# A change to a kernel

A Trainium2 kernel in raw Bass. Each change is traced through the code before it is run; then its result is given, and at the end why.

## The inputs

From the reference program:

~~~python
kernel_name = 'mk_xattn_seq_d1_seqx_r4_ef9d15'
~~~

The reference program's inputs, by name, type and shape:

~~~text
x: float32 [4, 512, 512]
ctx_2048: float32 [4, 64, 512]
L0_xattn_ln1_scale: float32 [512]
L0_xattn_ln1_offset: float32 [512]
L0_xattn_wq1: float32 [512, 2048]
L0_xattn_bq1: float32 [2048]
L0_xattn_wk1: float32 [512, 2048]
L0_xattn_bk1: float32 [2048]
L0_xattn_wv1: float32 [512, 2048]
L0_xattn_bv1: float32 [2048]
L0_xattn_wo1: float32 [2048, 512]
L0_xattn_bo1: float32 [512]
L0_xattn_bias_k1: float32 [1, 1, 16, 128]
L0_xattn_bias_v1: float32 [1, 1, 16, 128]
L0_xattn_ln2_scale: float32 [512]
L0_xattn_ln2_offset: float32 [512]
L0_xattn_wq2: float32 [512, 2048]
L0_xattn_bq2: float32 [2048]
L0_xattn_wk2: float32 [512, 2048]
L0_xattn_bk2: float32 [2048]
L0_xattn_wv2: float32 [512, 2048]
L0_xattn_bv2: float32 [2048]
L0_xattn_wo2: float32 [2048, 512]
L0_xattn_bo2: float32 [512]
L0_xattn_bias_k2: float32 [1, 1, 16, 128]
L0_xattn_bias_v2: float32 [1, 1, 16, 128]
L0_xattn_ln_mlp_scale: float32 [512]
L0_xattn_ln_mlp_offset: float32 [512]
L0_xattn_w_fc1: float32 [512, 2048]
L0_xattn_b_fc1: float32 [2048]
L0_xattn_w_fc2: float32 [2048, 512]
L0_xattn_b_fc2: float32 [512]
~~~

## The kernel

This version passes the check below. Parts that the changes do not touch are left out, as marked.

~~~python
import concourse.bass as bass
from concourse import mybir
from contextlib import ExitStack
F32 = mybir.dt.float32
F16 = mybir.dt.float16
U32 = mybir.dt.uint32
ALU = mybir.AluOpType
ACT = mybir.ActivationFunctionType
AX = mybir.AxisListType
RMAX = bass.bass_isa.ReduceOp.max
P = 128
B, Q, S, D, H, K, F = 4, 512, 64, 512, 16, 128, 2048
LAYERS = 2
C = D // P
TPB = Q // P
T = B * TPB
HS = H * S
BS = B * S
J = H // 2
G = 2
GH = H // G
FC = F // P
BLK = 512
EPS = 1e-5
QK_SCALE = float(K) ** -0.5
TOP = 2.0 ** 14
XTOP = 2.0 ** 11
LN_MAX = 23.0
EXP_MASK = 0x7F800000
WPARTS = 4
WB = FC // WPARTS
MLP_AHEAD = 3
W1_AT, W1_OUT = 8, 6
W2_AT, W2_OUT = 2, 0
VW_BANKS = 6
V_BQ, V_BK, V_BV, V_BIASK, V_BIASV, V_LNS = 0, H, 2 * H, 3 * H, 4 * H, 5 * H
# ... lines 37 to 43 left out
def program(nc, x_d, ctx_d, w_d, vec_d, rows_d, w12_d, y_d):
    with ExitStack() as ctx:
        def sb(name, shape, dt=F32):
            return ctx.enter_context(nc.sbuf_tensor(name, shape, dt))
        def sem(name):
            return ctx.enter_context(nc.semaphore(name))
        mreg = sb("mreg", [P, H, 1024])
# ... lines 51 to 57 left out
        hT = sb("hT", [P, 2, 2 * C, P], F16)
        xh = sb("xh", [P, D])
        xs = sb("xs", [P, 2, D], F16)
        crow = sb("crow", [P, D])
        vec = sb("vec", [P, V_ALL])
        kvb = sb("kvb", [P, LAYERS, 2, H])
        bq = sb("bq", [P, H])
        ones = sb("ones", [P, 1])
        neg_half = sb("neg_half", [P, 1])
        stats = sb("stats", [P, 6])
# ... lines 68 to 73 stand in the diff
        tot = sb("tot", [P, 2, H])
        mx = sb("mx", [P, 2, H])
        mw = sb("mw", [P, FC])
        lm = sb("lm", [P, 24])
        gm = sb("gm", [P, 24])
        msc = sb("msc", [P, G, C])
        up = sb("up", [P, 8])
# ... lines 81 to 85 left out
        UP_M, UP_VW, UP_H, UP_W1, UP_W2, UP_G = 0, 2, 3, 4, 5, 6
# ... lines 87 to 90 left out
        mblk = mreg[:].rearrange("p h (u n) -> p (h u) n", u=2)
        mblk16 = mreg[:].rearrange("p h n -> p (h n)").bitcast(F16).rearrange("p (k a n) -> p k a n", a=2, n=BLK)
        v16 = vreg[:].rearrange("p b j n -> p (b j n)").bitcast(F16).rearrange(
            "p (b j a n) -> p b j a n", b=B, j=J, a=2)
        vblk = vreg[:].rearrange("p b j n -> p (b j) n")
        vblk16 = vreg[:].rearrange("p b j n -> p (b j n)").bitcast(F16).rearrange("p (k a n) -> p k a n", a=2, n=BLK)
        cT = ls[:, 0].rearrange("p (c s) -> p c s", c=C)
        look = ls[:, 1].rearrange("p (s n) -> p s n", s=2)
        ctemp = ph[:].rearrange("p a n -> p (a n)").bitcast(F32).rearrange("p (s n) -> p s n", s=2)
        orow = qk_bias[:, 0, GH * S:]
        qk_flat = qk_bias[:].rearrange("p b n -> p (b n)")
# ... lines 102 to 107 stand in the diff
            return mreg[:, h, 0:BLK]
        def wqv_at(h):
# ... lines 110 to 114 left out
        def mlp_rows_at(b):
            flat = vblk16[:, 0:4] if b == 0 else mblk16[:, W2_AT + FC + 4 * (b - 1):W2_AT + FC + 4 * b]
            return flat.rearrange("p k a n -> p (k a n)").rearrange("p (q e t) -> p q e t", q=TPB, e=2 * C)
        pairs = [ctx.enter_context(nc.psum_tensor(f"pair{s}", [P, 2 * BLK], F32)) for s in range(2)]
        kvp = [ctx.enter_context(nc.psum_tensor(f"kvp{s}", [P, BLK], F32)) for s in range(2)]
        acc = [ctx.enter_context(nc.psum_tensor(f"acc{s}", [P, BLK], F32)) for s in range(2)]
# ... lines 121 to 124 left out
        s_row = sem("s_row")
        s_mrow = sem("s_mrow")
        s_x = [sem(f"s_x{b}") for b in range(B)]
        s_wk = [sem(f"s_wk{j}") for j in range(J)]
        s_wq = [sem(f"s_wq{j}") for j in range(J)]
        s_wv = [sem(f"s_wv{j}") for j in range(J)]
        s_wo = [sem(f"s_wo{j}") for j in range(J)]
        s_w1 = [sem(f"s_w1_{k}") for k in range(WPARTS)]
        s_w2 = [sem(f"s_w2_{k}") for k in range(WPARTS)]
        s_look = [sem(f"s_look{k}") for k in range(2)]
        s_hT = [sem(f"s_hT{k}") for k in range(2)]
        s_hm = [sem(f"s_hm{b}") for b in range(B)]
# ... lines 137 to 148 left out
        s_lookmag = sem("s_lookmag")
# ... lines 150 to 154 left out
        s_mhi = sem("s_mhi")
        s_mlo = sem("s_mlo")
# ... lines 157 to 159 left out
        s_crow = sem("s_crow")
# ... lines 161 to 164 left out
        s_bn = sem("s_bn")
        s_mv = sem("s_mv")
# ... lines 167 to 174 stand in the diff
        s_ls = sem("s_ls")
        s_top = sem("s_top")
# ... lines 177 to 185 left out
        s_plo = sem("s_plo")
        s_pv = sem("s_pv")
        s_xc = sem("s_xc")
        s_xr = sem("s_xr")
        s_mlpsc = sem("s_mlpsc")
        s_whi = sem("s_whi")
        s_wlo = sem("s_wlo")
# ... lines 193 to 197 left out
        s_fc2 = sem("s_fc2")
        s_y = sem("s_y")
# ... lines 200 to 217 stand in the diff
        def _(sp):
            x_v = x_d.rearrange("(i p) d -> p i d", p=P)
# ... lines 220 to 222 left out
            def load_wk(l, j):
                sp.dma_start(mreg[:, 2 * j:2 * j + 2, 0:BLK], w_src(l, WK, j)).then_inc(s_wk[j], 16)
# ... lines 225 to 231 stand in the diff
            def load_x(b):
# ... lines 233 to 248 stand in the diff
                    sp.wait_ge(s_pv, n - 1)
                sp.dma_start_transpose(pt_hi[:, n % 2], ph[:, 0]).then_inc(s_pthi[n % 2], 16)
            def turn_lo(n):
                sp.wait_ge(s_plo, n + 1)
                if n >= 1:
                    sp.wait_ge(s_pv, n)
                sp.dma_start_transpose(pt_lo[:], ph[:, 1]).then_inc(s_ptlo, 16)
# ... lines 256 to 264 left out
            load_wq(0, J - 1)
            sp.wait_ge(s_acc0, 1)
            sp.dma_start(crow[0:1, :], rows_d[R_BO:R_BO + 1, :]).then_inc(s_row, 16)
            load_x(0)
            for j in range(J):
# ... lines 270 to 287 stand in the diff
                        turn_rows(base + i + 2)
                    if last:
                        if i == 6:
# ... lines 291 to 311 stand in the diff
                            sp.wait_ge(s_ls, 2 * (base + 2 * TPB))
                            load_orow(l + 1)
                        if i >= 8:
                            load_wk(l + 1, i - 8)
                        if i >= 9:
                            sp.wait_ge(s_pv, base + 2 * TPB)
                            load_wq(l + 1, i - 9)
                if not last:
                    load_wq(l + 1, J - 1)
                    turn_hi(base + T - 1)
                    turn_lo(base + T - 1)
                    sp.wait_ge(s_acc0, l + 2)
                    sp.dma_start(crow[0:1, :], rows_d[R_BO + l + 1:R_BO + l + 2, :]).then_inc(s_row, 16)
                    sp.wait_ge(s_pv, base + T)
                    for j in range(J):
                        load_wo(l + 1, j)
# ... lines 328 to 342 stand in the diff
                    sp.dma_start(y_v[:, i, :], x[:, i, :]).then_inc(s_out, 16)
            sp.wait_ge(s_out, 16 * T)
        @block.gpsimd
        def _(pool):
            g = nc.gpsimd
            g.memset(neg_half[:], -0.5)
            g.memset(ones[:], 1.0).then_inc(s_const, 1)
            def all_max(count, at, cols):
                pool.wait_ge(s_lm, count)
                g.partition_all_reduce(gm[:, at:at + cols], lm[:, at:at + cols], P, RMAX).then_inc(s_gm, 1)
            def rstd_of(n):
                pool.wait_ge(s_mv, n + 1)
                g.tensor_scalar(ve[:], mv[:, 1:2], EPS, XTOP ** -2, ALU.add, ALU.mult).then_inc(s_ve, 1)
                pool.wait_ge(s_ve, n + 1)
                pool.wait_ge(s_const, 1)
                g.tensor_tensor(rstd[:], ve[:], neg_half[:], ALU.pow).then_inc(s_rstd, 1)
# ... lines 359 to 377 stand in the diff
                g.tensor_tensor(v, v, tot[:, n % 2, :].unsqueeze(2).to_broadcast([P, H, S]), ALU.mult).then_inc(s_prob, 1)
            def crow_part(l, h):
                pool.wait_ge(s_wo[h // 2], 16 * (l + 1))
                o = l * V_LAYER + V_BIASV + h
                g.tensor_scalar(ctemp[:, h % 2], wo_at(h), vec[:, o:o + 1], 1.0, ALU.mult, ALU.mult).then_inc(s_ctemp, 1)
                pool.wait_ge(s_ctemp, H * l + h + 1)
                if h:
                    pool.wait_ge(s_csum, H * l + h)
# ... lines 386 to 397 stand in the diff
                    pool.wait_ge(s_xc, base)
                g.memset(crow[:], 0.0).then_inc(s_acc0, 1)
# ... lines 400 to 402 left out
                all_max(3 + 3 * l, gm_layer(l) + 2, 2)
                if l:
# ... lines 405 to 419 stand in the diff
                normalise(base)
                rows_lo(base + 3)
                rstd_of(base + 4)
                normalise(base + 1)
# ... lines 424 to 477 stand in the diff
            def kv_evict(l, phase, j):
                u = pair_no(l, phase, j)
                act.wait_ge(s_kvmm, u + 1)
                for hh in range(2):
                    h = 2 * j + hh
                    dst = v_at(h) if phase else k_at(h)
                    last = a.activation(dst, kvp[j % 2][:, hh * BS:(hh + 1) * BS], ACT.Identity,
                                        bias=kvb[:, l, phase, h:h + 1])
                last.then_inc(s_kv, 1)
            def m_head(l, h):
# ... lines 488 to 491 left out
                a.activation(qk_bias[:, :, h * S:(h + 1) * S], acc[h % 2][:, 0:BS].rearrange("p (b s) -> p b s", b=B),
                             ACT.Copy, scale=QK_SCALE).then_inc(s_qkb, 1)
                act.wait_ge(s_mmm, n + 1)
                act.wait_ge(s_msc, G * l + h // GH + 1)
                for c in range(C):
# ... lines 497 to 518 stand in the diff
                    act.wait_ge(s_vwmm, k + 1 if b == 0 else B * (J * l + j + 1))
                    a.activation(v16[:, b, j, 0], vw_bank[(B * j + b) % VW_BANKS], ACT.Copy,
                                 scale=up[:, UP_VW:UP_VW + 1]).then_inc(s_vhi, 1)
# ... lines 522 to 527 left out
            def probs_hi(n):
                act.wait_ge(s_prob, n + 1)
                if n:
                    act.wait_ge(s_pthi[(n - 1) % 2], 16 * ((n - 1) // 2 + 1))
                a.activation(ph[:, 0], ls[:, n % 2], ACT.Copy, scale=TOP).then_inc(s_phi, 1)
            for l in range(LAYERS):
                base = T * l
                if l == 0:
                    act.wait_ge(s_kvb, 1)
                for j in range(J):
# ... lines 538 to 570 stand in the diff
                for i in range(2, T):
                    probs_hi(base + i - 1)
                    exps(base + i)
# ... lines 574 to 598 stand in the diff
            chained = [0]
            mags = [0]
            def link(instruction):
                chained[0] += 1
                instruction.then_inc(s_dve, 1)
                dve.wait_ge(s_dve, chained[0])
# ... lines 605 to 631 left out
            def m_scale(l, grp):
                at = gm_layer(l) + 2 * grp
                dve.wait_ge(s_gm, 2 + 3 * l + grp)
                link(v.tensor_scalar(bound[:, 0:1], gm[:, at:at + 1], gm[:, at + 1:at + 2], bound[:, 1 + l:2 + l],
                                     ALU.mult, ALU.mult))
                power(bound[:, 0:1], UP_M + grp)
                o = l * V_LAYER + V_LNS
                v.tensor_scalar(msc[:, grp], vec[:, o:o + C], up[:, UP_M + grp:UP_M + grp + 1], None,
                                ALU.mult).then_inc(s_msc, 1)
                dve.wait_ge(s_msc, G * l + grp + 1)
                link(v.tensor_scalar(dn_l[:, grp:grp + 1], dn[:, UP_M + grp:UP_M + grp + 1], QK_SCALE / XTOP, None,
# ... lines 643 to 655 stand in the diff
                                apply_absolute_value=True).then_inc(s_lookmag, 1)
            def row_stats(n):
                if n < T:
                    dve.wait_ge(s_x[n // TPB], 16)
                else:
                    dve.wait_ge(s_xr, n - T + 1)
                v.bn_stats(stats[:], x[:, n % T, :]).then_inc(s_bn, 1)
                dve.wait_ge(s_bn, n + 1)
                v.bn_aggr(mv[:], stats[:]).then_inc(s_mv, 1)
            def norm_rows(n):
                dve.wait_ge(s_rstd, n + 1)
                if n:
# ... lines 668 to 673 stand in the diff
                    dve.wait_ge(s_vhi, k + 1)
                    v.scalar_tensor_tensor(v16[:, b, j, 1], vw_bank[(B * j + b) % VW_BANKS], up[:, UP_VW:UP_VW + 1],
                                           v16[:, b, j, 0], ALU.mult, ALU.subtract).then_inc(s_vlo, 1)
            def tile_top(n):
                slot = n % 2
                b = n % T // TPB
                for grp in range(G):
                    at = slice(grp * BLK, (grp + 1) * BLK)
# ... lines 682 to 704 left out
            def probs_lo(n):
                dve.wait_ge(s_phi, n + 1)
                if n:
                    dve.wait_ge(s_ptlo, 16 * n)
                v.scalar_tensor_tensor(ph[:, 1], ls[:, n % 2], TOP, ph[:, 0], ALU.mult,
                                       ALU.subtract).then_inc(s_plo, 1)
            def tile_out(n):
                dve.wait_ge(s_pv, n + 1)
                dve.wait_ge(s_xc, n + 1)
                v.scalar_tensor_tensor(x[:, n % T, :], acc[n % 2][:], dn_vw[:, 0:1], x[:, n % T, :],
                                       ALU.mult, ALU.add).then_inc(s_xr, 1)
            def w_lo(k):
                landed, src, dst, col = w_block(k)
                dve.wait_ge(s_whi, k + 1)
                v.scalar_tensor_tensor(dst[:, 1], src, up[:, col:col + 1], dst[:, 0], ALU.mult,
                                       ALU.subtract).then_inc(s_wlo, 1)
# ... lines 721 to 734 left out
            for l in range(LAYERS):
                base = T * l
                last_layer = l == LAYERS - 1
                for j in range(J):
# ... lines 739 to 745 left out
                    if l and j == 3:
# ... lines 747 to 774 stand in the diff
                dve.wait_ge(s_lookmag, FC * (l + 1))
                at = gm_layer(l) + 4
                v.tensor_reduce(lm[:, at:at + 1], mx[:, 0, 0:J], AX.X, ALU.max)
                v.tensor_reduce(lm[:, at + 1:at + 2], mx[:, 1], AX.X, ALU.max)
# ... lines 779 to 794 stand in the diff
                row_stats(base + 4)
                vw_lo(l, 3)
                tile_sums(base + 1)
# ... lines 798 to 803 stand in the diff
                        norm_rows(base + i + 2)
# ... lines 805 to 828 stand in the diff
                        power(gm[:, gm_layer(l) + 6:gm_layer(l) + 7], col)
                        if last_layer:
                            link(v.tensor_tensor(dn_f[:, 1:2], dn[:, UP_W2:UP_W2 + 1], dn[:, UP_G:UP_G + 1], ALU.mult))
                        else:
                            at = gm_layer(l) + 6
                            link(v.tensor_scalar(bound[:, 4:5], gm[:, at:at + 1], bound[:, 3:4], float(D),
                                                 ALU.mult, ALU.mult))
# ... lines 836 to 868 stand in the diff
        def _(pe):
            t_ = nc.tensor
            def kv_pair(l, phase, j):
# ... lines 872 to 881 left out
                last.then_inc(s_kvmm, 1)
            def m_head(l, h):
# ... lines 884 to 888 left out
                elif l:
# ... lines 890 to 901 stand in the diff
            def vw_pair(l, j):
                pe.wait_ge(s_wo[j], 16 * (l + 1))
                pe.wait_ge(s_kv, pair_no(l, 1, j) + 1)
                for b in range(B):
                    k = B * j + b
                    if k >= VW_BANKS:
                        pe.wait_ge(s_vlo, B * J * l + k - VW_BANKS + 1)
# ... lines 909 to 914 left out
                    for par in range(2):
                        last = t_.matmul(vw_bank[k % VW_BANKS][par * S:(par + 1) * S, :],
                                         v_at(2 * j + par)[:, b * S:(b + 1) * S], wo_at(2 * j + par),
                                         start=True, stop=True)
                    last.then_inc(s_vwmm, 1)
            def logits(n):
                l, i = divmod(n, T)
                b = i // TPB
# ... lines 923 to 929 stand in the diff
                    pe.wait_ge(s_ls, 2 * (n - 1))
                for grp in range(G):
                    for c in range(C):
                        for half, mhalf in ((0, 0), (0, 1), (1, 0)):
                            last = t_.matmul(pairs[slot][:, grp * BLK:(grp + 1) * BLK], hT[:, slot, half * C + c, :],
# ... lines 935 to 937 left out
            def attend(n):
# ... lines 939 to 947 left out
                for half, vhalves in ((0, (0, 1)), (1, (0,))):
                    if half:
                        pe.wait_ge(s_ptlo, 16 * (n + 1))
                    for j in range(J):
                        for vhalf in vhalves:
                            last = t_.matmul(acc[slot][:], pt_lo[:, j, :] if half else pt_hi[:, slot, j, :],
                                             v16[:, b, j, vhalf], start=(j == 0 and half + vhalf == 0),
                                             stop=(j == J - 1 and half == 1))
                last.then_inc(s_pv, 1)
            def fc1(b, f):
# ... lines 958 to 964 stand in the diff
                for c in range(C):
                    for whalf, half in ((0, 0), (0, 1), (1, 0)):
                        last = t_.matmul(kvp[f % 2][:], w[:, whalf, c * P:(c + 1) * P], rows[:, :, half * C + c, :],
                                         start=(c == 0 and whalf + half == 0), stop=(c == C - 1 and whalf == 1))
                last.then_inc(s_fc1, 1)
# ... lines 970 to 978 stand in the diff
                        pe.wait_ge(s_y, TPB * (b - 1) + q + 1)
                    for half, whalf in ((0, 0), (0, 1), (1, 0)):
                        last = t_.matmul(pairs[q // 2][:, (q % 2) * BLK:(q % 2 + 1) * BLK],
                                         gh[:, f % 2, half, q * P:(q + 1) * P], w[:, whalf],
                                         start=(f == 0 and half + whalf == 0), stop=(f == FC - 1 and half == 1))
                    if f == FC - 1 and q < TPB - 1:
                        last.then_inc(s_fc2t, 1)
                last.then_inc(s_fc2, 1)
            pe.wait_ge(s_const, 1)
            for l in range(LAYERS):
# ... lines 989 to 1003 left out
                pe.wait_ge(s_vlo, B * J * l + 27)
                t_.matmul(acc[0][:], ones[:, 0:1].to_broadcast([P, P]), crow[:], start=True, stop=True).then_inc(s_crowmm, 1)
                for i in range(2, T):
                    logits(base + i)
                    attend(base + i - 2)
# ... lines 1009 to 1025 stand in the diff
    from concourse.bass_utils import run_bass_kernel_spmd
    w = {k.replace("L0_xattn_", ""): np.asarray(v) for k, v in inputs.items()}
# ... lines 1028 to 1056 left out
~~~

## The check

Each version is built for the chip and then run in the instruction-level simulator with its race detector on. The run must end, and the outputs must be finite and agree with the reference within bounds. A version can fail by a data race, a semaphore race, a deadlock, NaN or inf, wrong values, a read of memory that it has not written, or a refusal by the build. The simulator fills memory that was never written with NaN and refuses most reads of bytes that still belong to an earlier tile.

## Change 1, to the kernel above

~~~diff
--- before.py
+++ after.py
@@ -68,6 +68,10 @@
         mv = sb("mv", [P, 2])
         ve = sb("ve", [P, 1])
         rstd = sb("rstd", [P, 1])
+        stats_m = sb("stats_m", [P, 6])
+        mv_m = sb("mv_m", [P, 2])
+        ve_m = sb("ve_m", [P, 1])
+        rstd_m = sb("rstd_m", [P, 1])
         top = sb("top", [P, 2, H])
         ntop = sb("ntop", [P, 2, H])
         etop = sb("etop", [P, 2, H])
@@ -102,6 +106,10 @@
         g32 = qk_flat[:, 0:2 * Q].rearrange("p (s n) -> p s n", s=2)
         gh = qk_flat[:, 2 * Q:4 * Q].bitcast(F16).rearrange("p (s a n) -> p s a n", s=2, a=2)
         srow_m, orow_m = vblk[:, 4], vblk[:, 5]
+        def xh_m(m):
+            return vblk[:, 6] if m < TPB else xh[:]
+        def xs_m(m):
+            return vblk16[:, 7] if m < TPB else xs[:]
         def k_at(h):
             return mreg[:, h, BLK:BLK + BS]
         def wk_at(h):
@@ -167,8 +175,16 @@
         s_ve = sem("s_ve")
         s_rstd = sem("s_rstd")
         s_xh = sem("s_xh")
-        s_xm = sem("s_xm")
-        s_xa = sem("s_xa")
+        s_mbn = sem("s_mbn")
+        s_mmv = sem("s_mmv")
+        s_mve = sem("s_mve")
+        s_mrstd = sem("s_mrstd")
+        s_mxh = sem("s_mxh")
+        s_mxm = sem("s_mxm")
+        s_mxa = sem("s_mxa")
+        s_mxhi = sem("s_mxhi")
+        s_mxlo = sem("s_mxlo")
+        s_mxc = sem("s_mxc")
         s_xhi = sem("s_xhi")
         s_xlo = sem("s_xlo")
         s_L = sem("s_L")
@@ -200,18 +216,21 @@
         block = ctx.enter_context(nc.Block())
         def pair_no(l, phase, j):
             return 2 * J * l + J * phase + j
-        MLP0 = T * LAYERS
+        ATT = T * LAYERS
         def turned(eng, n):
-            if n < MLP0:
-                eng.wait_ge(s_hT[n % 2], 16 * (n // 2 + 1))
-            else:
-                b, q = divmod(n - MLP0, TPB)
-                eng.wait_ge(s_hm[b], 16 * (q + 1))
+            eng.wait_ge(s_hT[n % 2], 16 * (n // 2 + 1))
+        def turned_m(eng, m):
+            eng.wait_ge(s_hm[m // TPB], 16 * (m % TPB + 1))
+        def w1_no(f):
+            return f if f < MLP_AHEAD else 2 * f - MLP_AHEAD + 1
+        def w2_no(f):
+            return MLP_AHEAD + 2 * f if f <= FC - MLP_AHEAD else FC + f
+        w_order = sorted([(w1_no(f), 0, f) for f in range(FC)] + [(w2_no(f), 1, f) for f in range(FC)])
         def w_block(k):
-            f = k // 2
-            if k % 2 == 0:
-                return s_w1[f // WB], vblk[:, W1_AT + f], vblk16[:, W1_OUT + f], UP_W1
-            return s_w2[f // WB], mblk[:, W2_AT + f], mblk16[:, W2_OUT + f], UP_W2
+            _, second, f = w_order[k]
+            if second:
+                return s_w2[f // WB], mblk[:, W2_AT + f], mblk16[:, W2_OUT + f], UP_W2
+            return s_w1[f // WB], vblk[:, W1_AT + f], vblk16[:, W1_OUT + f], UP_W1
         def late_blocks(f):
             return range(2 * (f + MLP_AHEAD), min(2 * (f + MLP_AHEAD + 1), 2 * FC))
         @block.sync
@@ -225,7 +244,7 @@
             def load_wq(l, j):
                 sp.dma_start(vreg[:, 0:2, j, :], w_src(l, WQ, j)).then_inc(s_wq[j], 16)
             def load_wv(l, j):
-                sp.wait_ge(s_mlo, H * l + 2 * j + 2)
+                sp.wait_ge(s_mlo, 2 * (H * l + 2 * j + 2))
                 sp.dma_start(vreg[:, 0:2, j, :], w_src(l, WV, j)).then_inc(s_wv[j], 16)
             def load_wo(l, j):
                 sp.dma_start(vreg[:, 2:4, j, :], w_src(l, WO, j)).then_inc(s_wo[j], 16)
@@ -233,16 +252,20 @@
                 sp.dma_start(x[:, b * TPB:(b + 1) * TPB, :], x_v[:, b * TPB:(b + 1) * TPB, :]).then_inc(s_x[b], 16)
             def load_orow(l):
                 sp.dma_start(orow, rows_d[R_LNO + l:R_LNO + l + 1, :].to_broadcast([P, D])).then_inc(s_orow, 16)
+            def load_look(l, n):
+                if FC * l + n >= 2:
+                    sp.wait_ge(s_lookmag, FC * l + n - 1)
+                at = (l * FC + n) * BLK
+                sp.dma_start(look[:, n % 2], w12_d[:, at:at + BLK]).then_inc(s_look[n % 2], 16)
             def turn_rows(n):
                 sp.wait_ge(s_xlo, n + 1)
-                src = xs[:].rearrange("p a d -> p (a d)")
-                if n < MLP0:
-                    if n >= 2:
-                        sp.wait_ge(s_L, 2 * (n - 1))
-                    sp.dma_start_transpose(hT[:, n % 2], src).then_inc(s_hT[n % 2], 16)
-                else:
-                    b, q = divmod(n - MLP0, TPB)
-                    sp.dma_start_transpose(mlp_rows_at(b)[:, q], src).then_inc(s_hm[b], 16)
+                if n >= 2:
+                    sp.wait_ge(s_L, 2 * (n - 1))
+                sp.dma_start_transpose(hT[:, n % 2], xs[:].rearrange("p a d -> p (a d)")).then_inc(s_hT[n % 2], 16)
+            def turn_mlp(m):
+                sp.wait_ge(s_mxlo, m + 1)
+                b, q = divmod(m, TPB)
+                sp.dma_start_transpose(mlp_rows_at(b)[:, q], xs_m(m).rearrange("p a d -> p (a d)")).then_inc(s_hm[b], 16)
             def turn_hi(n):
                 sp.wait_ge(s_phi, n + 1)
                 if n >= 2:
@@ -270,18 +293,26 @@
                 load_wo(0, j)
             for l in range(LAYERS):
                 base = T * l
+                load_look(l, 0)
+                load_look(l, 1)
                 for j in range(J):
                     load_wv(l, j)
-                if l == 0:
-                    for b in range(1, B):
-                        load_x(b)
+                    load_look(l, j + 2)
+                for n in range(J + 2, FC):
+                    load_look(l, n)
                 turn_rows(base)
                 turn_rows(base + 1)
+                if l == 0:
+                    load_x(1)
                 turn_rows(base + 2)
+                if l == 0:
+                    load_x(2)
                 last = l == LAYERS - 1
                 for i in range(1, T):
                     turn_hi(base + i - 1)
                     turn_lo(base + i - 1)
+                    if l == 0 and i == 1:
+                        load_x(3)
                     if not last and i == T - 1:
                         sp.dma_start(cT, ctx_d.rearrange("p (c s) -> p c s", c=C)).then_inc(s_ctx, 16)
                     if i + 2 < T:
@@ -291,21 +322,17 @@
                             sp.wait_ge(s_pv, base + TPB)
                             sp.dma_start(srow_m, rows_d[R_MLP_S:R_MLP_S + 1, :].to_broadcast([P, D])).then_inc(s_mrow, 16)
                             sp.dma_start(orow_m, rows_d[R_MLP_O:R_MLP_O + 1, :].to_broadcast([P, D])).then_inc(s_mrow, 16)
+                        if i >= 8 and i % 2 == 0:
+                            turn_mlp((i - 8) // 2)
                         for n in range(WPARTS):
-                            if i == 10 + n:
+                            if i == 10 + n + n // 2:
                                 sp.wait_ge(s_pv, base + 2 * TPB + TPB * (n // 2))
                                 at = W1_AT + n * WB
                                 sp.dma_start(vblk[:, at:at + WB, :].rearrange("p k n -> p (k n)"),
                                              w12_d[:, n * WB * BLK:(n + 1) * WB * BLK]).then_inc(s_w1[n], 16)
-                        if i == 13:
-                            turn_rows(MLP0)
-                        if i == 14:
-                            turn_rows(MLP0 + 1)
-                            turn_rows(MLP0 + 2)
-                            sp.wait_ge(s_xc, MLP0)
+                        if i == 15:
+                            sp.wait_ge(s_xc, ATT)
                             sp.dma_start(crow[:], rows_d[R_BFC2:R_BFC2 + 1, :].to_broadcast([P, D])).then_inc(s_row, 16)
-                        if i == 15:
-                            turn_rows(MLP0 + 3)
                     else:
                         if i == 8:
                             sp.wait_ge(s_L, 2 * (base + 2 * TPB))
@@ -328,15 +355,16 @@
                 else:
                     sp.wait_ge(s_L, 2 * (base + T))
                     for n in range(WPARTS):
+                        if n == 1:
+                            turn_hi(base + T - 1)
+                            turn_lo(base + T - 1)
                         at = W2_AT + n * WB
                         src = w12_d[:, FC * BLK + n * WB * BLK:FC * BLK + (n + 1) * WB * BLK]
                         sp.dma_start(mblk[:, at:at + WB, :].rearrange("p k n -> p (k n)"), src).then_inc(s_w2[n], 16)
-                    turn_hi(base + T - 1)
-                    turn_lo(base + T - 1)
             for b in range(B):
                 if b + 1 < B:
                     for q in range(TPB):
-                        turn_rows(MLP0 + TPB * (b + 1) + q)
+                        turn_mlp(TPB * (b + 1) + q)
                 for q in range(TPB):
                     i = TPB * b + q
                     sp.wait_ge(s_y, i + 1)
@@ -359,19 +387,28 @@
             def rows_lo(n):
                 pool.wait_ge(s_xhi, n + 1)
                 g.tensor_tensor(xs[:, 1], xh[:], xs[:, 0], ALU.subtract).then_inc(s_xlo, 1)
-            def mlp_affine(n):
-                pool.wait_ge(s_xh, n + 1)
+            def rstd_mlp(m):
+                pool.wait_ge(s_mmv, m + 1)
+                g.tensor_scalar(ve_m[:], mv_m[:, 1:2], EPS, XTOP ** -2, ALU.add, ALU.mult).then_inc(s_mve, 1)
+                pool.wait_ge(s_mve, m + 1)
+                g.tensor_tensor(rstd_m[:], ve_m[:], neg_half[:], ALU.pow).then_inc(s_mrstd, 1)
+            def affine_mlp(m):
+                pool.wait_ge(s_mxh, m + 1)
                 pool.wait_ge(s_mlpsc, 1)
-                g.tensor_tensor(xh[:], xh[:], srow_m, ALU.mult).then_inc(s_xm, 1)
-                pool.wait_ge(s_xm, n - MLP0 + 1)
-                g.tensor_tensor(xh[:], xh[:], orow_m, ALU.add).then_inc(s_xa, 1)
+                g.tensor_tensor(xh_m(m), xh_m(m), srow_m, ALU.mult).then_inc(s_mxm, 1)
+                pool.wait_ge(s_mxm, m + 1)
+                g.tensor_tensor(xh_m(m), xh_m(m), orow_m, ALU.add).then_inc(s_mxa, 1)
+            def lo_mlp(m):
+                pool.wait_ge(s_mxhi, m + 1)
+                g.tensor_tensor(xs_m(m)[:, 1], xh_m(m), xs_m(m)[:, 0], ALU.subtract).then_inc(s_mxlo, 1)
             def add_crow(n):
                 pool.wait_ge(s_xh, n + 1)
-                if n < MLP0:
-                    pool.wait_ge(s_crow, n // T + 1)
-                else:
-                    pool.wait_ge(s_row, 16 * (LAYERS + 1))
+                pool.wait_ge(s_crow, n // T + 1)
                 g.tensor_tensor(x[:, n % T, :], x[:, n % T, :], crow[:], ALU.add).then_inc(s_xc, 1)
+            def add_crow_mlp(m):
+                pool.wait_ge(s_mxh, m + 1)
+                pool.wait_ge(s_row, 16 * (LAYERS + 1))
+                g.tensor_tensor(x[:, m, :], x[:, m, :], crow[:], ALU.add).then_inc(s_mxc, 1)
             def normalise(n):
                 pool.wait_ge(s_rc, n + 1)
                 v = ls[:, n % 2].rearrange("p (h s) -> p h s", h=H)
@@ -386,12 +423,6 @@
                 else:
                     pool.wait_ge(s_row, 16 * (l + 1))
                 g.tensor_tensor(crow[:], crow[:], ctemp[:, h % 2], ALU.add).then_inc(s_csum, 1)
-            def w_hi(k):
-                landed, src, dst, col = w_block(k)
-                pool.wait_ge(landed, 16)
-                if k >= 4:
-                    pool.wait_ge(s_wlo, k - 3)
-                g.tensor_scalar(dst[:, 0], src, up[:, col:col + 1], 1.0, ALU.mult, ALU.mult).then_inc(s_whi, 1)
             for l in range(LAYERS):
                 base = T * l
                 if l:
@@ -405,15 +436,13 @@
                     pool.wait_ge(s_ptlo, 16 * base)
                 else:
                     pool.wait_ge(s_vec, 16)
-                for h in range(GH):
+                for h in range(H):
                     crow_part(l, h)
                 rstd_of(base)
                 rows_lo(base)
                 rstd_of(base + 1)
                 rows_lo(base + 1)
                 rstd_of(base + 2)
-                for h in range(GH, H):
-                    crow_part(l, h)
                 all_max(4 + 3 * l, gm_layer(l) + 4, 3)
                 rows_lo(base + 2)
                 rstd_of(base + 3)
@@ -424,54 +453,43 @@
                 for i in range(4):
                     add_crow(base + i)
                 for i in range(2, T):
+                    late = l == LAYERS - 1 and i >= 6
+                    q = (i - 6) // 2
                     if i + 2 < T:
                         add_crow(base + i + 2)
                     if i + 3 < T:
                         rstd_of(base + i + 3)
                     if i + 2 < T:
                         rows_lo(base + i + 2)
-                    if l == LAYERS - 1:
-                        if i == 13:
-                            rstd_of(MLP0)
-                            mlp_affine(MLP0)
-                            rows_lo(MLP0)
-                            rstd_of(MLP0 + 1)
-                        if i == 14:
-                            mlp_affine(MLP0 + 1)
-                            rows_lo(MLP0 + 1)
-                            rstd_of(MLP0 + 2)
-                            mlp_affine(MLP0 + 2)
-                            rows_lo(MLP0 + 2)
-                            rstd_of(MLP0 + 3)
-                        if i == 15:
-                            mlp_affine(MLP0 + 3)
-                            w_hi(0)
-                            rows_lo(MLP0 + 3)
+                    if late and i % 2 == 0 and q > 0:
+                        lo_mlp(q - 1)
                     normalise(base + i)
-            for k in range(1, 2 * MLP_AHEAD):
-                w_hi(k)
-            for q in range(TPB):
-                add_crow(MLP0 + q)
+                    if late and q < TPB:
+                        if i % 2 == 0:
+                            rstd_mlp(q)
+                        else:
+                            affine_mlp(q)
             for b in range(B):
                 for f in range(FC):
                     n = FC * b + f
-                    row = MLP0 + TPB * (b + 1) + f // 4
-                    if b + 1 < B and f % 4 == 0:
-                        rstd_of(row)
+                    m = TPB * (b + 1) + f // 3
+                    more = b + 1 < B and f < 12
+                    if more and f % 3 == 0:
+                        rstd_mlp(m)
+                    if more and f % 3 == 2:
+                        lo_mlp(m)
                     pool.wait_ge(s_gelu, n + 1)
                     if n >= 2:
                         pool.wait_ge(s_fc2, n - 1)
                     g.tensor_scalar(gh[:, f % 2, 0], g32[:, f % 2], up[:, UP_G:UP_G + 1], 1.0,
                                     ALU.mult, ALU.mult).then_inc(s_ghi, 1)
-                    if b == 0:
-                        for k in late_blocks(f):
-                            w_hi(k)
-                    if b + 1 < B and f % 4 == 1:
-                        mlp_affine(row)
-                    if b + 1 < B and f % 4 == 2:
-                        rows_lo(row)
-                    if b + 1 < B and f % 4 == 3:
-                        add_crow(row)
+                    if more and f % 3 == 1:
+                        affine_mlp(m)
+                    if f >= 12:
+                        if b == 0:
+                            add_crow_mlp(f - 12)
+                        if b + 1 < B:
+                            add_crow_mlp(TPB * (b + 1) + f - 12)
         @block.scalar
         def _(act):
             a = nc.scalar
@@ -497,22 +515,29 @@
                     last = a.activation(m16[:, h, :, c, 0, :],
                                         pairs[h % 2][:, c * BS:(c + 1) * BS].rearrange("p (b s) -> p b s", b=B),
                                         ACT.Copy, scale=msc[:, h // GH, c:c + 1])
-                last.then_inc(s_mhi, 1)
-            def look_at(l, n):
-                if l:
-                    act.wait_ge(s_plo, T * l)
-                if FC * l + n >= 2:
-                    act.wait_ge(s_lookmag, FC * l + n - 1)
-                at = (l * FC + n) * BLK
-                act.dma_start(look[:, n % 2], w12_d[:, at:at + BLK]).then_inc(s_look[n % 2], 16)
+                    if c % 2:
+                        last.then_inc(s_mhi, 1)
             def rows_hi(n):
-                if n < MLP0:
-                    act.wait_ge(s_xh, n + 1)
-                else:
-                    act.wait_ge(s_xa, n - MLP0 + 1)
+                act.wait_ge(s_xh, n + 1)
                 if n:
                     turned(act, n - 1)
                 a.activation(xs[:, 0], xh[:], ACT.Copy).then_inc(s_xhi, 1)
+            def hi_mlp(m):
+                act.wait_ge(s_mxa, m + 1)
+                if m == TPB:
+                    turned(act, ATT - 1)
+                if m:
+                    turned_m(act, m - 1)
+                a.activation(xs_m(m)[:, 0], xh_m(m), ACT.Copy).then_inc(s_mxhi, 1)
+            def w_hi(k):
+                landed, src, dst, col = w_block(k)
+                act.wait_ge(landed, 16)
+                if k == 0:
+                    act.wait_ge(s_mxlo, TPB)
+                    turned_m(act, TPB - 1)
+                if k >= 2:
+                    act.wait_ge(s_wlo, k - 1 if k < 4 else k - 3)
+                a.activation(dst[:, 0], src, ACT.Copy, scale=up[:, col:col + 1]).then_inc(s_whi, 1)
             def vw_hi(l, j):
                 for b in range(B):
                     k = B * (J * l + j) + b
@@ -538,33 +563,24 @@
                     kv_evict(l, 0, j)
                 for h in range(H):
                     m_head(l, h)
-                    if h == 1:
-                        look_at(l, 0)
-                        look_at(l, 1)
-                    if h == 5:
-                        look_at(l, 2)
-                    if h == 9:
-                        look_at(l, 3)
                 for j in range(J):
                     kv_evict(l, 1, j)
-                    if j < 6:
-                        look_at(l, 4 + 2 * j)
-                        look_at(l, 5 + 2 * j)
-                    if j == 2:
+                    if j == 3:
                         rows_hi(base)
-                    if j == 4:
+                    if j == 5:
                         rows_hi(base + 1)
+                rows_hi(base + 2)
                 exps(base)
-                rows_hi(base + 2)
                 act.wait_ge(s_vwsc, l + 1)
                 act.wait_ge(s_csum, H * (l + 1))
                 vw_hi(l, 0)
                 vw_hi(l, 1)
+                probs_hi(base)
+                vw_hi(l, 2)
                 exps(base + 1)
-                vw_hi(l, 2)
-                probs_hi(base)
+                vw_hi(l, 3)
                 rows_hi(base + 3)
-                for j in range(3, J):
+                for j in range(4, J):
                     vw_hi(l, j)
                 act.wait_ge(s_crowmm, l + 1)
                 a.activation(crow[:], acc[0][:], ACT.Copy).then_inc(s_crow, 1)
@@ -574,25 +590,28 @@
                     if i + 2 < T:
                         rows_hi(base + i + 2)
                     if l == LAYERS - 1:
-                        if i == 13:
-                            rows_hi(MLP0)
-                        if i == 14:
-                            rows_hi(MLP0 + 1)
-                            rows_hi(MLP0 + 2)
+                        if i >= 8 and i % 2 == 0:
+                            hi_mlp((i - 8) // 2)
                         if i == 15:
-                            rows_hi(MLP0 + 3)
+                            for k in range(MLP_AHEAD):
+                                w_hi(k)
                 probs_hi(base + T - 1)
+            for k in range(MLP_AHEAD, 2 * MLP_AHEAD):
+                w_hi(k)
             for b in range(B):
                 for f in range(FC):
                     n = FC * b + f
-                    if b + 1 < B and f % 4 == 2:
-                        rows_hi(MLP0 + TPB * (b + 1) + f // 4)
+                    if b + 1 < B and f < 12 and f % 3 == 2:
+                        hi_mlp(TPB * (b + 1) + f // 3)
                     act.wait_ge(s_fc1, n + 1)
                     if n >= 2:
                         act.wait_ge(s_g, n - 1)
                     o = V_BFC1 + f
                     a.activation(g32[:, f % 2], kvp[f % 2][:], ACT.Gelu, scale=dn_f[:, 0:1],
                                  bias=vec[:, o:o + 1]).then_inc(s_gelu, 1)
+                    if b == 0:
+                        for k in late_blocks(f):
+                            w_hi(k)
         @block.vector
         def _(dve):
             v = nc.vector
@@ -643,13 +662,14 @@
                                      ALU.mult))
             def m_lo(l, h):
                 n = H * l + h
-                dve.wait_ge(s_mhi, n + 1)
                 for c in range(C):
+                    dve.wait_ge(s_mhi, 2 * n + c // 2 + 1)
                     last = v.scalar_tensor_tensor(m16[:, h, :, c, 1, :],
                                                   pairs[h % 2][:, c * BS:(c + 1) * BS].rearrange("p (b s) -> p b s", b=B),
                                                   msc[:, h // GH, c:c + 1], m16[:, h, :, c, 0, :],
                                                   ALU.mult, ALU.subtract)
-                last.then_inc(s_mlo, 1)
+                    if c % 2:
+                        last.then_inc(s_mlo, 1)
             def look_mag(l, n):
                 dve.wait_ge(s_look[n % 2], 16 * (FC // 2 * l + n // 2 + 1))
                 v.tensor_reduce(mw[:, n:n + 1], look[:, n % 2], AX.X, ALU.max,
@@ -668,6 +688,19 @@
                     dve.wait_ge(s_xlo, n)
                 v.tensor_scalar(xh[:], x[:, n % T, :], mv[:, 0:1], rstd[:, 0:1], ALU.subtract,
                                 ALU.mult).then_inc(s_xh, 1)
+            def stats_mlp(m):
+                dve.wait_ge(s_xr, T * (LAYERS - 1) + m + 1)
+                v.bn_stats(stats_m[:], x[:, m, :]).then_inc(s_mbn, 1)
+                dve.wait_ge(s_mbn, m + 1)
+                v.bn_aggr(mv_m[:], stats_m[:]).then_inc(s_mmv, 1)
+            def norm_mlp(m):
+                dve.wait_ge(s_mrstd, m + 1)
+                if m == TPB:
+                    dve.wait_ge(s_xlo, ATT)
+                if m:
+                    dve.wait_ge(s_mxlo, m)
+                v.tensor_scalar(xh_m(m), x[:, m, :], mv_m[:, 0:1], rstd_m[:, 0:1], ALU.subtract,
+                                ALU.mult).then_inc(s_mxh, 1)
             def vw_lo(l, j):
                 for b in range(B):
                     k = B * (J * l + j) + b
@@ -747,28 +780,29 @@
                         tile_out(base - 1)
                     if j == J // 2 - 1:
                         m_max(l, 0)
-                    if j == J // 2:
+                    if j == J - 2:
                         m_scale(l, 0)
                 m_max(l, 1)
-                m_scale(l, 1)
                 for h in range(H):
+                    if h == GH - 2:
+                        m_scale(l, 1)
                     m_lo(l, h)
-                    if h % 4 == 3:
-                        look_mag(l, h // 4)
+                    if h % 2:
+                        look_mag(l, h // 2)
                 for j in range(J):
-                    if j == 0:
+                    if j == 1:
                         row_stats(base)
-                    if j == 2:
+                    if j == 3:
                         norm_rows(base)
                         row_stats(base + 1)
-                    if j == 4:
+                    if j == 5:
                         norm_rows(base + 1)
                         row_stats(base + 2)
                     dve.wait_ge(s_wo[j], 16 * (l + 1))
                     magnitude(mx[:, 1, 2 * j:2 * j + 2], vreg[:, 2:4, j, :])
-                    if j < 6:
-                        look_mag(l, 4 + 2 * j)
-                        look_mag(l, 5 + 2 * j)
+                    if j < J // 2:
+                        look_mag(l, J + 2 * j)
+                        look_mag(l, J + 2 * j + 1)
                     dve.wait_ge(s_kv, pair_no(l, 1, j) + 1)
                     magnitude(mx[:, 0, j:j + 1], vreg[:, 1, j, :])
                 dve.wait_ge(s_mag, mags[0])
@@ -779,16 +813,16 @@
                 v.tensor_reduce(lm[:, at + 2:at + 3], mw[:], AX.X, ALU.max).then_inc(s_lm, 1)
                 norm_rows(base + 2)
                 row_stats(base + 3)
+                tile_top(base)
                 dve.wait_ge(s_gm, 4 + 3 * l)
                 link(v.tensor_scalar(bound[:, 0:1], gm[:, at:at + 1], gm[:, at + 1:at + 2], float(K), ALU.mult, ALU.mult))
                 power(bound[:, 0:1], UP_VW)
                 v.tensor_scalar(dn_vw[:], dn[:, UP_VW:UP_VW + 1], 1.0 / TOP, None, ALU.mult).then_inc(s_vwsc, 1)
                 dve.wait_ge(s_vwsc, l + 1)
-                tile_top(base)
                 vw_lo(l, 0)
                 tile_sums(base)
+                vw_lo(l, 1)
                 tile_top(base + 1)
-                vw_lo(l, 1)
                 vw_lo(l, 2)
                 probs_lo(base)
                 norm_rows(base + 3)
@@ -798,6 +832,8 @@
                 for j in range(4, J):
                     vw_lo(l, j)
                 for i in range(2, T):
+                    late = last_layer and i >= 6
+                    q = (i - 6) // 2
                     tile_top(base + i)
                     probs_lo(base + i - 1)
                     if i + 2 < T:
@@ -805,24 +841,16 @@
                     if i + 3 < T:
                         row_stats(base + i + 3)
                     tile_out(base + i - 2)
-                    if last_layer:
-                        if i == 12:
-                            dve.wait_ge(s_mrow, 32)
-                            link(v.tensor_scalar(srow_m, srow_m, up[:, UP_H:UP_H + 1], 1.0 / XTOP, ALU.mult, ALU.mult))
-                            v.tensor_scalar(orow_m, orow_m, up[:, UP_H:UP_H + 1], None,
-                                            ALU.mult).then_inc(s_mlpsc, 1)
-                        if i == 13:
-                            row_stats(MLP0)
-                            norm_rows(MLP0)
-                            row_stats(MLP0 + 1)
-                        if i == 14:
-                            norm_rows(MLP0 + 1)
-                            row_stats(MLP0 + 2)
-                            norm_rows(MLP0 + 2)
-                            row_stats(MLP0 + 3)
-                        if i == 15:
-                            norm_rows(MLP0 + 3)
-                            w_lo(0)
+                    if last_layer and i == 7:
+                        dve.wait_ge(s_mrow, 32)
+                        link(v.tensor_scalar(srow_m, srow_m, up[:, UP_H:UP_H + 1], 1.0 / XTOP, ALU.mult, ALU.mult))
+                        v.tensor_scalar(orow_m, orow_m, up[:, UP_H:UP_H + 1], None,
+                                        ALU.mult).then_inc(s_mlpsc, 1)
+                    if late and q < TPB:
+                        if i % 2 == 0:
+                            stats_mlp(q)
+                        else:
+                            norm_mlp(q)
                     tile_sums(base + i)
                     if i == 3:
                         col = UP_W2 if last_layer else UP_W1
@@ -836,33 +864,36 @@
                             link(v.tensor_tensor(bound[:, 4:5], bound[:, 4:5], gm[:, 4:5], ALU.add))
                             power(bound[:, 4:5], UP_G)
                             link(v.tensor_tensor(dn_f[:, 0:1], dn[:, UP_W1:UP_W1 + 1], dn[:, UP_H:UP_H + 1], ALU.mult))
-            probs_lo(MLP0 - 1)
+            w_lo(0)
             w_lo(1)
-            tile_out(MLP0 - 2)
-            for k in range(2, 2 * MLP_AHEAD):
+            w_lo(2)
+            probs_lo(ATT - 1)
+            tile_out(ATT - 2)
+            for k in range(MLP_AHEAD, 2 * MLP_AHEAD):
                 w_lo(k)
-            tile_out(MLP0 - 1)
+            tile_out(ATT - 1)
             for b in range(B):
                 for f in range(FC):
                     n = FC * b + f
-                    row = MLP0 + TPB * (b + 1) + f // 4
-                    if b + 1 < B and f % 4 == 0:
-                        row_stats(row)
+                    m = TPB * (b + 1) + f // 3
+                    more = b + 1 < B and f < 12
+                    if more and f % 3 == 0:
+                        stats_mlp(m)
                     dve.wait_ge(s_ghi, n + 1)
                     v.scalar_tensor_tensor(gh[:, f % 2, 1], g32[:, f % 2], up[:, UP_G:UP_G + 1], gh[:, f % 2, 0],
                                            ALU.mult, ALU.subtract).then_inc(s_g, 1)
                     if b == 0:
                         for k in late_blocks(f):
                             w_lo(k)
-                    if b + 1 < B and f % 4 == 0:
-                        norm_rows(row)
+                    if more and f % 3 == 0:
+                        norm_mlp(m)
                 for q in range(TPB):
                     i = TPB * b + q
                     if q < TPB - 1:
                         dve.wait_ge(s_fc2t, (TPB - 1) * b + q + 1)
                     else:
                         dve.wait_ge(s_fc2, FC * (b + 1))
-                    dve.wait_ge(s_xc, MLP0 + i + 1)
+                    dve.wait_ge(s_mxc, i + 1)
                     v.scalar_tensor_tensor(x[:, i, :], pairs[q // 2][:, (q % 2) * BLK:(q % 2 + 1) * BLK], dn_f[:, 1:2],
                                            x[:, i, :], ALU.mult, ALU.add).then_inc(s_y, 1)
         @block.tensor
@@ -890,12 +921,12 @@
                     pe.wait_ge(s_xr, T * l)
                 t_.matmul(acc[h % 2][:, 0:BS], bq[:, h:h + 1].to_broadcast([P, P]), k_at(h),
                           start=True, stop=True).then_inc(s_qkbmm, 1)
-                if h >= 2:
-                    pe.wait_ge(s_mlo, n - 1)
-                elif l:
+                pe.wait_ge(s_wq[h // 2], 16 * (l + 1))
+                if h < 2 and l:
                     pe.wait_ge(s_ls, 2 * T * l)
-                pe.wait_ge(s_wq[h // 2], 16 * (l + 1))
                 for c in range(C):
+                    if h >= 2:
+                        pe.wait_ge(s_mlo, 2 * (n - 2) + c // 2 + 1)
                     last = t_.matmul(pairs[h % 2][:, c * BS:(c + 1) * BS], wqv_at(h)[:, c * P:(c + 1) * P], k_at(h),
                                      start=True, stop=True)
                 last.then_inc(s_mmm, 1)
@@ -923,7 +954,7 @@
                 slot = n % 2
                 pe.wait_ge(s_hT[slot], 16 * (n // 2 + 1))
                 if i == 0:
-                    pe.wait_ge(s_mlo, H * (l + 1))
+                    pe.wait_ge(s_mlo, 2 * H * (l + 1))
                 elif i == 2:
                     pe.wait_ge(s_vlo, B * J * l + 30)
                 if i >= 2:
@@ -958,7 +989,7 @@
                 n = FC * b + f
                 if n >= 2:
                     pe.wait_ge(s_gelu, n - 1)
-                pe.wait_ge(s_wlo, 2 * f + 1)
+                pe.wait_ge(s_wlo, w1_no(f) + 1)
                 pe.wait_ge(s_hm[b], 16 * TPB)
                 rows = mlp_rows_at(b)
                 w = vblk16[:, W1_OUT + f]
@@ -970,9 +1001,9 @@
             def fc2(b, f):
                 n = FC * b + f
                 pe.wait_ge(s_g, n + 1)
-                pe.wait_ge(s_wlo, 2 * f + 2)
+                pe.wait_ge(s_wlo, w2_no(f) + 1)
                 if n == 0:
-                    pe.wait_ge(s_ls, 2 * MLP0)
+                    pe.wait_ge(s_ls, 2 * ATT)
                 w = mblk16[:, W2_OUT + f]
                 for q in range(TPB):
                     if f == 0 and b:
@@ -1009,17 +1040,12 @@
                 attend(base + T - 2)
             fc1(0, 0)
             fc1(0, 1)
-            attend(MLP0 - 1)
+            attend(ATT - 1)
             fc2(0, 0)
-            for b in range(B):
-                if b:
-                    fc1(b, 0)
-                    fc1(b, 1)
-                    fc2(b, 0)
-                for f in range(1, FC):
-                    if f + 1 < FC:
-                        fc1(b, f + 1)
-                    fc2(b, f)
+            for n in range(1, B * FC):
+                if n + 1 < B * FC:
+                    fc1((n + 1) // FC, (n + 1) % FC)
+                fc2(n // FC, n % FC)
 def kernel(**inputs):
     import numpy as np
     import concourse.bacc as bacc
~~~

### Trace

1. Hunks in order.
- New tiles `stats_m`, `mv_m`, `ve_m`, `rstd_m`.
- `xh_m`, `xs_m`: scratch in vblk block 6 and vblk16 block 7 for m<4, otherwise `xh`, `xs`.
- Semaphores `s_mbn`…`s_mxc` replace `s_xm`, `s_xa`.
- `w_order` with `w1_no`/`w2_no` gives a new order of weight blocks.
- Sync: `load_look` moves here, `load_x` is spread out, `turn_mlp` is added, and the W1/W2 loads are shifted.
- Pool: MLP helpers are separate, `w_hi` leaves, and crow adds sit at f>=12.
- Scalar: `w_hi` arrives, `hi_mlp` is added, and `s_mhi` is counted twice per head.
- Vector: `m_lo` in halves, `stats_mlp`/`norm_mlp`, new order of `w_lo`, and `s_mxc` waits.
- Tensor: `s_mlo` in halves, `s_wlo` counts from `w1_no`/`w2_no`, and one flat fc1/fc2 loop.

2. Halved `s_mhi`/`s_mlo`. Each head increments each twice, after c=1 and c=3. `dve.wait_ge(s_mhi, 2 * n + c // 2 + 1)` gives 2n+1 for c=0,1 and 2n+2 for c=2,3. PE, for h>=2, waits `2 * (n - 2) + c // 2 + 1` before writing the same pair half, so it waits for head n-2's half. With C*BS = 1024 columns, c=0,1 fill one 2 KiB bank and c=2,3 the next, so the halves are bank-aligned. Final counts 2*H*(l+1) and, in `load_wv`, 2*(H*l+2j+2) agree.

3. Early MLP scratch in vblk 6 and 7. Can attend still be reading batch 0's VW there? `norm_mlp(0)` runs on Vector at i=7, after `tile_out(base + 5)`, which waits `s_pv` >= base+6. Batch 0 needs only base+4. `xs_m` is written after `s_mxa`, later still. Then `w_hi(0)` and `w_hi(1)` write vblk16 blocks 6 and 7; the line `act.wait_ge(s_mxlo, TPB)` with `turned_m(act, TPB - 1)` covers the readers.

4. Could the tail deadlock? `w_hi(0)` at i=15 needs `s_mxlo`>=4. Pool issues `lo_mlp(3)` at i=14, after Scalar's `hi_mlp(3)` at i=14, which needs `affine_mlp(3)` at i=13. Sync issues `turn_mlp(3)` at i=14. W1 part loads are at i = 10, 11, 13, 14. `w_hi(2)` wants `s_wlo`>=1; Vector's `w_lo(0)` follows its i=15 trip, whose inputs Scalar has already issued. No cycle appears. All transposes stay on the sync queue, one stream.

5. Block order. W1 f takes 0,1,2 and then 2f-2 (4,6,…,28). W2 f takes 3+2f up to f=13 (3,5,…,29), then 30 and 31 for f=14,15. All 32 are distinct, so position equals key. fc1/fc2 wait position+1, which is right.

6. In-place shift: does each `w_hi` wait for the reader of the bytes it overwrites? mblk and mblk16 blocks are the same 2 KiB. Destination f is `mblk16[W2_OUT + f]` = block f, and source f is `mblk[W2_AT + f]` = block f+2, so writing f destroys source f-2. W1 likewise (6+f over 8+f-2).
- k=2 (W1 2) destroys W1 0 at position 0: needs 1, waits 1.
- k=4 (W1 3) destroys position 1: needs 2; its own wait is 1, but k=3 has already waited 2 on the same engine.
- k=6 needs 3, waits 3. k=7 needs 4, waits 4. k=8 needs 5, waits 5.
- k=30 (W2 14) destroys source W2 12, position 27: needs 28, waits 27.
- k=31 (W2 15) destroys source W2 13, position 29: needs 30, waits 28.
The gap of four positions fails at the tail, where W1 has run out.

7. Does another wait supply the missing order? Scalar issues k=30,31 at f=12 of b=0. Before them it waits `s_fc1`>=13 and `s_g`>=11. `s_g`=11 comes from Vector's trip f=10, before that trip's `w_lo(26)` and `w_lo(27)`. PE's fc1(0,12) follows fc2(0,10), whose largest waits are `s_g`>=11 and `s_wlo`>=24; fc1 itself waits `s_wlo`>=23. `hi_mlp(7)` at f=11 reaches back to `norm_mlp(7)` on Vector at f=9. Nothing reaches `w_lo(29)`, which Vector issues at f=11. So Scalar's write of block 15 by `w_hi(31)` and Vector's read of block 15 by `w_lo(29)` are unordered, as are `w_hi(30)` and `w_lo(27)` on block 14. This is a data race.

8. Crow adds. In b=0, Pool at f>=12 does `add_crow_mlp(f - 12)` and then `add_crow_mlp(TPB + f - 12)`. The `s_mxc` order is rows 0,4,1,5,2,6,3,7. Vector waits `dve.wait_ge(s_mxc, i + 1)`: for i=3 it waits 4, which row 5's add meets, while row 3's add is the seventh. Row 3's add is issued at f=15 after `s_ghi` 16. Vector's other waits, `s_ghi` 16 and `s_fc2` 16 (through `s_g`), come from work before that add. So Vector's update of `x[:, 3, :]` and Pool's add to it are unordered too. Rows 1 and 2 are covered, since their adds precede Pool's f=15 hi instruction in queue and Vector awaits `s_ghi` 16, though the GPSIMD page's core warning makes even that loose.

9. Remaining places. `load_look` keeps the two-slot wait on `s_lookmag`. The flat PE loop only moves fc1(b+1,0) ahead of fc2(b,15); its `s_gelu` and `s_hm` waits remain. Scalar reading SBUF with a [P,1] `scale` operand and writing F16 to SBUF is legal.

10. Weighing. Two places lack an ordering edge: the weight split at k=30,31, met first, and the row 3 bias add at the end of batch 0. Values may still come out right if timing is kind, but a race detector should object on any schedule. Forecast: a data race, first at the last W2 blocks.

Verdict before the run: it fails with a data race (chance of passing: 4 in 100).

### Result

The version failed with a data race.

~~~text
RaceCondition: Single-core race (core 0)
WRITE(mreg) without proper synchronization with prior op READ(mreg) which is DVE instruction #922, but this WRITE is only synchronized with DVE instructions through #921.
Prior Instruction I-4715 : DVE TensorScalarPtr wait:S[s_whi]>=28 out=[dt.float16@mreg_set+12800:[[32768, 128], [1, 512]]] in=[dt.float32@mreg_set+7168:[[16384, 128], [1, 512]], dt.float32@up_set+5:[[8, 128], [1, 1]], dt.float16@mreg_set+12288:[[32768, 128], [1, 512]]] op0=AluOpType.mult reverse0=False op1=AluOpType.subtract reverse1=False apply_transpose=False is_tensor_scalar_addr=False is_scalar_tensor_tensor=True is_tensor_tensor_scan=False negate_second_output=False  update:S[s_wlo]++1
Current Instruction I-2528 : ACT Activation wait:S[s_wlo]>=27 out=[dt.float16@mreg_set+14336:[[32768, 128], [1, 512]]] in=[dt.float32@mreg_set+8192:[[16384, 128], [1, 512]], 0, dt.float32@up_set+5:[[8, 128], [1, 1]], 0] func=ActivationFunctionType.Copy  update:S[s_whi]++1
~~~

## Trying a fix

Step 6 found it: ACT `s_wlo`>=27 with output 14336 is `w_hi(30)` on block 14; DVE #922, `s_whi`>=28, is `w_lo(27)` reading 7168. Positions 30 and 31 need 28 and 30. The row-order slip of step 8 is mended in the `s_mxc` wait.

~~~diff
--- before.py
+++ after.py
@@ -537,5 +537,5 @@
                     turned_m(act, TPB - 1)
                 if k >= 2:
-                    act.wait_ge(s_wlo, k - 1 if k < 4 else k - 3)
+                    act.wait_ge(s_wlo, k - 1 if k < 4 or k >= 2 * FC - 2 else k - 3)
                 a.activation(dst[:, 0], src, ACT.Copy, scale=up[:, col:col + 1]).then_inc(s_whi, 1)
             def vw_hi(l, j):
@@ -894,5 +894,5 @@
                     else:
                         dve.wait_ge(s_fc2, FC * (b + 1))
-                    dve.wait_ge(s_mxc, i + 1)
+                    dve.wait_ge(s_mxc, i + 1 if b else 2 * q + 1)
                     v.scalar_tensor_tensor(x[:, i, :], pairs[q // 2][:, (q % 2) * BLK:(q % 2 + 1) * BLK], dn_f[:, 1:2],
                                            x[:, i, :], ALU.mult, ALU.add).then_inc(s_y, 1)
~~~

The last two blocks now wait for 29 and 30, covering the readers at positions 27 and 29. `w_lo(28)` and `w_lo(29)` belong to Vector's trip 11 and need only high halves issued earlier, so no cycle forms. Batch 0 waits for `s_mxc` 1, 3, 5, 7, matching rows 0 to 3 in Pool's alternating order; later batches keep their counts. A further hidden fault in the tail remains the main risk. Chance of passing: 86 in 100.

The patched version passed the check.

The pass bears out the weight cure: block 31 waits for exactly the reader it needs, while block 30 waits for 29 where 28 would do, so it also waits for `w_lo(28)`, which it need not. The `s_mxc` hunk recounts correctly but was never tested alone. Block 4 needs 2 and gets it from block 3's wait, ahead of it on the same engine. The patched version was not run on a chip.

## Why change 1 failed

The deciding rule, from the code, is that the write must be ordered after the last reader of the overwritten block, by its own wait on `s_wlo` or by another path. Before the change, blocks alternated W1 and W2, so block f-2 of the same weight sat at k-4 and `k - 3` was exact.

The Trainium skill's architecture page calls unsynchronized concurrent access by independent engines a real hazard, so the result on a chip could be wrong; this was not run on one.

The trace in hindsight. Step 6 decided it. Its second pair, k = 31, recounts correctly, though the run stopped before it. Step 7 rightly found no other edge.

Step 8's second fault, the row 3 bias add, recounts correctly too, but no run shows it alone, since the patched version mended both places at once.

One aside in step 8 is false: the warning it cites concerns a Pool instruction that reads partitions another core has just written. Each core finishes its share of one instruction before it starts the next, so the completion behind `s_ghi` 16 does cover the adds to rows 1 and 2.

The doubt about deadlock in step 4 is eased by the patched version, which keeps that tail and ran to its end in the simulator.

To carry over. When the order of an in-place conversion changes, recompute for each block which earlier block's source it overwrites and that block's new position; a fixed distance such as `k - 3` holds only while the two weights alternate, so check the head and the tail, where they do not.
